# A change to a kernel

A Trainium2 kernel in Tile for eight cores. Each change is traced through the code before it is run; then its result is given, and at the end why.

## The inputs

From the reference program:

~~~python
kernel_name = 'mk_decoder_preln_d1_seqx_r4_80c261'
~~~

The reference program's inputs, by name, type and shape, before any split over the cores:

~~~text
x: bfloat16 [16, 256, 512]
ctx_2048: bfloat16 [16, 256, 512]
L0_attn_w_qkv: bfloat16 [512, 1536]
L0_attn_w_out: bfloat16 [512, 512]
L0_attn_decay_param: bfloat16 [16]
L0_xattn_encoding: bfloat16 [2, 1, 1, 512, 16]
L0_xattn_Wq: bfloat16 [256, 256]
L0_xattn_bq: bfloat16 [256]
L0_xattn_Wk: bfloat16 [256, 256]
L0_xattn_bk: bfloat16 [256]
L0_xattn_Wv: bfloat16 [256, 256]
L0_xattn_bv: bfloat16 [256]
L0_xattn_Wm: bfloat16 [256, 256]
L0_xattn_bm: bfloat16 [256]
L0_ffn_router_w: bfloat16 [8, 512]
L0_ffn_w1: bfloat16 [8, 704, 512]
L0_ffn_w2: bfloat16 [8, 512, 352]
~~~

## The kernel

This version passes the check below. Parts that the changes do not touch are left out, as marked.

~~~python
import concourse.bass as bass
from concourse import mybir
from concourse.libnrt import PhysicalAddress, get_dma_mask_from_physical, logical_to_physical_core_id
F32 = mybir.dt.float32
I32 = mybir.dt.int32
BF16 = mybir.dt.bfloat16
AF = mybir.ActivationFunctionType
ALU = mybir.AluOpType
CH = ("core_a", "core_b", "hbm")
EPS = 1e-5
CAP = 96
IB0 = (0, 128, 224)
def input_shard_spec():
    return {
        "x": (CH, None, None),
        "ctx_2048": (CH, None, None),
        "L0_ffn_w1": (CH, None, None),
        "L0_ffn_w2": (CH, None, None),
    }
def kernel(tc, ins, outs):
    nc = tc.nc
    with (
        tc.sbuf_pool(name="const", bufs=1) as cp,
        tc.sbuf_pool(name="work", bufs=1) as wp,
        tc.psum_pool(name="ps", bufs=1) as pp,
    ):
        Kern(nc, tc, ins, outs[0], cp, wp, pp).build()
class Kern:
    def __init__(self, nc, tc, ins, out, cp, wp, pp):
        self.nc, self.tc, self.ins, self.out = nc, tc, ins, out
        self.cp, self.wp, self.pp = cp, wp, pp
    def big(self, dt=F32, shape=(128, 1024)):
        return self.pp.tile(list(shape), dt, tag="s", bufs=2, name="s")
    def small(self, dt=F32, shape=(128, 512)):
        return self.pp.tile(list(shape), dt, tag="m", bufs=3, name="m")
    def one_bank(self, dt=F32, shape=(128, 512)):
        return self.pp.tile(list(shape), dt, tag="pv", bufs=1, name="pv")
    def bank(self, b):
        return (lambda dt=F32, shape=(128, 512): self.big(dt, shape)) if b == 0 else self.small
    def t2k(self, shape, dt=BF16, name="t"):
        return self.wp.tile(list(shape), dt, name=name, tag="t2k", bufs=10)
    def loads(self):
        nc, ins, cp, wp = self.nc, self.ins, self.cp, self.wp
        b2 = lambda ap: ap.rearrange("(a p) h -> p a h", p=128)
        xc1 = wp.tile([128, 4, 512], BF16, name="xc1", tag="g8", bufs=4)
        self.x_sb = [self.t2k([128, 2, 512], name="x0"), xc1[:, 0:2]]
        self.ctx = [self.t2k([128, 2, 512], name="ctx0"), xc1[:, 2:4]]
        self.wqkv = wp.tile([128, 4, 1536], BF16, name="wqkv", tag="w12", bufs=1)
        self.wnat = [wp.tile([128, 2, 2, 256], BF16, name=f"wnat{i}", tag="att", bufs=3) for i in range(2)]
        self.enc = cp.tile([128, 2, 4, 16], BF16, name="enc")
        self.brow = self.t2k([1, 4, 256], name="brow")
        self.wout = cp.tile([128, 4, 512], BF16, name="wout")
        self.rw = cp.tile([8, 512], BF16, name="rw")
        self.decrow = cp.tile([1, 16], BF16, name="decrow")
        self.w1n = wp.tile([128, 6, 512], BF16, name="w1n", tag="g8", bufs=4)
        self.w2n = wp.tile([128, 4, 352], BF16, name="w2n", tag="g8", bufs=4)
        sy, ac, gp = nc.sync, nc.scalar, nc.gpsimd
        sy.dma_start(out=self.x_sb[0][:], in_=b2(ins["x"][0]))
        sy.dma_start(out=self.decrow[:], in_=ins["L0_attn_decay_param"][:].unsqueeze(0))
        wq = ins["L0_attn_w_qkv"].rearrange("(a p) (w c) -> w p a c", p=128, w=3)
        for w in (1, 0, 2):
            (gp if w == 2 else ac).dma_start(out=self.wqkv[:, :, w * 512:(w + 1) * 512], in_=wq[w])
        for wi, nm in enumerate(("Wk", "Wq", "Wv", "Wm")):
            sy.dma_start(out=self.wnat[wi // 2][:, wi % 2], in_=ins["L0_xattn_" + nm].rearrange("(a p) i -> p a i", p=128))
        sy.dma_start(out=self.ctx[0][:], in_=b2(ins["ctx_2048"][0]))
        for c in range(2):
            sy.dma_start(out=self.enc[:, c], in_=ins["L0_xattn_encoding"][c, 0, 0].rearrange("(a p) d -> p a d", p=128))
        for wi, nm in enumerate(("bk", "bq", "bv", "bm")):
            sy.dma_start(out=self.brow[:, wi, :], in_=ins["L0_xattn_" + nm][:].unsqueeze(0))
        sy.dma_start(out=self.wout[:], in_=ins["L0_attn_w_out"].rearrange("(a p) i -> p a i", p=128))
        sy.dma_start(out=self.x_sb[1], in_=b2(ins["x"][1]))
        sy.dma_start(out=self.ctx[1], in_=b2(ins["ctx_2048"][1]))
        w1 = ins["L0_ffn_w1"][0]
        for g in range(2):
            r0 = g * 352
            sy.dma_start(out=self.w1n[:, g * 3:g * 3 + 2, :], in_=b2(w1[r0:r0 + 256, :]))
            sy.dma_start(out=self.w1n[:, g * 3 + 2, :], in_=w1[r0 + 224:r0 + 352, :])
        sy.dma_start(out=self.w2n[:], in_=ins["L0_ffn_w2"][0].rearrange("(a p) i -> p a i", p=128))
        sy.dma_start(out=self.rw[:], in_=ins["L0_ffn_router_w"][:, :])
    def consts(self):
        nc, cp = self.nc, self.cp
        V, S, G, T = nc.vector, nc.scalar, nc.gpsimd, nc.tensor
        def sel(t, op, base, pattern, cm, fill=0.0):
            G.affine_select(out=t[:], in_=t[:], compare_op=op, fill=fill, base=base, pattern=pattern, channel_multiplier=cm)
        self.ident = cp.tile([128, 128], BF16, name="ident")
        G.memset(self.ident[:], 0.0)
        sel(self.ident, ALU.not_equal, 0, [[-1, 128]], 1, fill=1.0)
        self.hsel = cp.tile([128, 4], BF16, name="hsel")
        G.memset(self.hsel[:], 1.0)
        sel(self.hsel, ALU.is_ge, 0, [[-32, 4]], 1)
        sel(self.hsel, ALU.is_ge, 31, [[32, 4]], -1)
        self.hbc = cp.tile([16, 4, 4, 32], BF16, name="hbc")
        G.memset(self.hbc[:], 1.0)
        sel(self.hbc, ALU.is_equal, 0, [[-4, 4], [-1, 4], [0, 32]], 1)
        self.hmask = cp.tile([128, 8], F32, name="hmask")
        G.memset(self.hmask[:], 1.0)
        sel(self.hmask, ALU.is_ge, 0, [[-16, 8]], 1)
        sel(self.hmask, ALU.is_ge, 15, [[16, 8]], -1)
        self.ones = cp.tile([128, 128], BF16, name="ones")
        G.memset(self.ones[:], 1.0)
        self.tri = cp.tile([128, 128], BF16, name="tri")
        G.memset(self.tri[:], 1.0)
        sel(self.tri, ALU.is_gt, 0, [[1, 128]], -1)
        self.iota = cp.tile([128, CAP], BF16, name="iota")
        G.iota(self.iota[:], pattern=[[1, CAP]], base=0, channel_multiplier=0, allow_small_or_imprecise_dtypes=True)
        self.iota8 = cp.tile([128, 8], F32, name="iota8")
        G.iota(self.iota8[:], pattern=[[1, 8]], base=0, channel_multiplier=0, allow_small_or_imprecise_dtypes=True)
    def decay(self):
        nc, cp = self.nc, self.cp
        V, S, G, T = nc.vector, nc.scalar, nc.gpsimd, nc.tensor
        dec = cp.tile([1, 16], F32, name="dec")
        S.activation(dec[:], self.decrow[:], AF.Exp, scale=-1.0)
        V.tensor_scalar(out=dec[:], in0=dec[:], scalar1=1.0, scalar2=None, op0=ALU.add)
        V.reciprocal(dec[:], dec[:])
        decex = self.t2k([1, 16, 32], F32, name="decex")
        V.tensor_copy(out=decex[:], in_=dec[:].unsqueeze(2).to_broadcast([1, 16, 32]))
        onesf = cp.tile([1, 1], F32, name="onesf")
        V.memset(onesf[:], 1.0)
        dps = self.small()
        for cb in range(4):
            T.matmul(dps[:, cb:cb + 1], lhsT=decex[:, cb * 4:cb * 4 + 4, :].rearrange("p a b -> p (a b)"), rhs=onesf[:],
                     start=True, stop=True)
        self.deccol = cp.tile([128, 4], F32, name="deccol")
        V.tensor_copy(out=self.deccol[:], in_=dps[:, 0:4])
    def layernorm(self, dst, src, log=False):
        V, wp = self.nc.vector, self.wp
        st = wp.tile([128, 2, 6], F32, name="ln_st", bufs=2)
        mv = wp.tile([128, 2, 2], F32, name="ln_mv", bufs=2)
        for tb in range(2):
            V.bn_stats(st[:, tb, :], src[:, tb, :])
            V.bn_aggr(mv[:, tb, :], st[:, tb, :])
        v = wp.tile([128, 2], F32, name="ln_v", bufs=2)
        y = wp.tile([128, 2], F32, name="ln_y", bufs=2)
        V.tensor_scalar(out=v[:], in0=mv[:, :, 1], scalar1=EPS, scalar2=None, op0=ALU.add)
# ... lines 135 to 139 left out
        for tb in range(2):
            V.tensor_scalar(out=dst[:, tb, :], in0=src[:, tb, :], scalar1=mv[:, tb, 0:1], scalar2=y[:, tb:tb + 1],
                            op0=ALU.subtract, op1=ALU.mult)
    def newton(self, y, v, mv):
        V, wp = self.nc.vector, self.wp
        vh = wp.tile([128, 2], F32, name="ln_vh", bufs=2)
        z = wp.tile([128, 2], F32, name="ln_z", bufs=2)
        si = wp.tile([128, 2], I32, name="ln_si", bufs=2)
        V.tensor_scalar(out=vh[:], in0=mv[:, :, 1], scalar1=EPS, scalar2=-0.5, op0=ALU.add, op1=ALU.mult)
        V.tensor_scalar(out=si[:], in0=v[:].bitcast(I32), scalar1=1, scalar2=None, op0=ALU.logical_shift_right)
        V.tensor_scalar(out=y[:].bitcast(I32), in0=si[:], scalar1=-1.0, scalar2=float(0x5F3759DF), op0=ALU.mult, op1=ALU.add)
        c = lambda t, k: t[:, k:k + 1]
        for _ in range(3):
            for k in range(2):
                V.tensor_scalar(out=c(z, k), in0=c(y, k), scalar1=c(y, k), scalar2=c(vh, k), op0=ALU.mult, op1=ALU.mult)
            for k in range(2):
                V.tensor_scalar(out=c(y, k), in0=c(z, k), scalar1=1.5, scalar2=c(y, k), op0=ALU.add, op1=ALU.mult)
    def transpose_rows(self, dst, src, evac, alloc):
        for tb in range(2):
            tp = alloc(BF16)
            for hb in range(4):
                self.nc.tensor.transpose(tp[:, hb * 128:(hb + 1) * 128], src[:, tb, hb * 128:(hb + 1) * 128], self.ident[:])
            evac(dst[:, :, tb * 128:(tb + 1) * 128], tp[:].rearrange("p (a b) -> p a b", a=4))
    def vcopy(self, o, i):
        self.nc.vector.tensor_copy(out=o, in_=i)
    def scopy(self, o, i):
        self.nc.scalar.copy(o, i)
    def stage1(self, b):
        nc, wp = self.nc, self.wp
        V, S, T = nc.vector, nc.scalar, nc.tensor
# ... lines 170 to 176 left out
        W = 2
# ... lines 178 to 182 left out
        def proj(which, w):
            ps = bank()
            for cb in range(W):
                for kb in range(4):
                    c0 = which * 512 + (w + cb) * 128
                    T.matmul(ps[:, cb * 256:(cb + 1) * 256], lhsT=self.wqkv[:, kb, c0:c0 + 128], rhs=xnT[:, kb, :],
                             start=(kb == 0), stop=(kb == 3))
            return ps
        def phi(ps, dst, w):
            S.activation(fl(ex, w), ps[:, 0:n], AF.Exp)
            V.tensor_scalar(out=fl(ex, w), in0=fl(ex, w), scalar1=1.0, scalar2=None, op0=ALU.min)
            V.scalar_tensor_tensor(out=fl(dst, w), in0=ps[:, 0:n], scalar=0.0, in1=fl(ex, w), op0=ALU.max, op1=ALU.add)
        def scan(dst, src, cb):
            V.tensor_tensor_scan(out=dst[:, cb, :], data0=self.deccol[:, cb:cb + 1].to_broadcast([128, 256]),
                                 data1=src[:, cb, :], initial=0.0, op0=ALU.mult, op1=ALU.add)
        tiny = (lambda dt, shape: self.pp.tile(list(shape), dt, tag="pv", bufs=1, name="tiny")) if b == 0 else self.small
        den = None
# ... lines 200 to 208 left out
        den = tiny(F32, (128, 2, 16))
        for tt in range(2):
# ... lines 211 to 213 left out
        dm = wp.tile([128, 2, 16], F32, name="dm", bufs=2)
        V.tensor_scalar(out=dm[:], in0=den[:], scalar1=1e-6, scalar2=None, op0=ALU.max)
        db = wp.tile([128, 2, 16], BF16, name="db", bufs=2)
# ... lines 217 to 220 left out
        V.tensor_tensor(out=fl(kv, 0), in0=vps[:, 0:n], in1=fl(kk, 0), op=ALU.mult)
        yield
        dT = tiny(BF16, (16, 256))
        for tt in range(2):
            T.transpose(dT[:, tt * 128:(tt + 1) * 128], db[:, tt, :], self.ident[:])
        rT = wp.tile([16, 256], BF16, name="rT", bufs=2)
# ... lines 227 to 230 left out
        V.tensor_tensor(out=fl(kv, 2), in0=vps[:, 0:n], in1=fl(kk, 2), op=ALU.mult)
# ... lines 232 to 243 left out
        for tt in range(2):
# ... lines 245 to 250 left out
    def xprep(self):
        nc, cp, wp = self.nc, self.cp, self.wp
        V, S, T = nc.vector, nc.scalar, nc.tensor
        self.wT = cp.tile([128, 3, 2, 256], BF16, name="wT")
# ... lines 255 to 263 left out
        nc.gpsimd.tensor_copy(out=bperm[:].rearrange("p w (h d) -> p w h d", h=16),
                      in_=self.brow[:, 0:3, :].rearrange("p w (d h) -> p w h d", h=16))
        bps = self.small()
        for k in range(3):
            for ot in range(2):
                T.matmul(bps[:, k * 2 + ot:k * 2 + ot + 1], lhsT=bperm[:, k, ot * 128:(ot + 1) * 128], rhs=self.ones[0:1, 0:1],
                         start=True, stop=True)
        self.bcol = cp.tile([128, 6], F32, name="bcol")
        V.tensor_copy(out=self.bcol[:], in_=bps[:, 0:6])
        encr = self.t2k([128, 2, 4, 8, 16], name="encr")
        for c in range(2):
            nc.gpsimd.tensor_copy(out=encr[:, c], in_=self.enc[:, c].unsqueeze(2).to_broadcast([128, 4, 8, 16]))
        ev = encr[:, 1].rearrange("p a h (j two) -> p two (a h) j", two=2)[:, 0]
        nc.gpsimd.tensor_scalar(out=ev, in0=ev, scalar1=-1.0, scalar2=None, op0=ALU.mult)
        self.rope = cp.tile([128, 2, 512], BF16, name="rope")
        for c in range(2):
            tp = self.small(BF16)
            for nb in range(4):
                T.transpose(tp[:, nb * 128:(nb + 1) * 128], encr[:, c, nb].rearrange("p h d -> p (h d)"), self.ident[:])
            S.copy(self.rope[:, c, :], tp[:])
    def xprep2(self):
        nc, cp = self.nc, self.cp
        V, T = nc.vector, nc.tensor
        self.mT = cp.tile([128, 2, 256], BF16, name="mT")
        wmp = self.t2k([128, 2, 256], name="wmp")
        for tb in range(2):
            nc.gpsimd.tensor_copy(out=wmp[:, tb, :].rearrange("p (h d) -> p h d", h=16),
                          in_=self.wnat[1][:, 1, tb, :].rearrange("p (d h) -> p h d", h=16))
        tp = self.small(BF16)
        for ot in range(2):
            for tb in range(2):
                T.transpose(tp[:, ot * 256 + tb * 128: ot * 256 + tb * 128 + 128], wmp[:, tb, ot * 128:(ot + 1) * 128], self.ident[:])
        V.tensor_copy(out=self.mT[:], in_=tp[:].rearrange("p (a b) -> p a b", a=2))
        bvb = cp.tile([128, 2], BF16, name="bvb")
        V.tensor_copy(out=bvb[:], in_=self.bcol[:, 4:6])
        cps = self.small()
        for tb in range(2):
            for ot in range(2):
                T.matmul(cps[:, tb:tb + 1], lhsT=self.mT[:, ot, tb * 128:(tb + 1) * 128], rhs=bvb[:, ot:ot + 1],
                         start=(ot == 0), stop=False)
            T.matmul(cps[:, tb:tb + 1], lhsT=self.brow[:, 3, tb * 128:(tb + 1) * 128], rhs=self.ones[0:1, 0:1], start=False, stop=True)
        self.ccol = cp.tile([128, 2], F32, name="ccol")
        V.tensor_copy(out=self.ccol[:], in_=cps[:, 0:2])
        self.rwT = cp.tile([128, 4, 8], BF16, name="rwT")
        tp = self.small(BF16)
        for hb in range(4):
            T.transpose(tp[:, hb * 8:(hb + 1) * 8], self.rw[:, hb * 128:(hb + 1) * 128], self.ident[0:8, 0:8])
        V.tensor_copy(out=self.rwT[:], in_=tp[:, 0:32].rearrange("p (a b) -> p a b", a=4))
    def rope_proj(self, wi, src, dst, alloc):
        V, S, T = self.nc.vector, self.nc.scalar, self.nc.tensor
        E = self.nc.gpsimd if wi == 0 else V
        swap = [i ^ 1 for i in range(32)]
        for ot in range(2):
            p0 = alloc()
            for ib in range(2):
                T.matmul(p0[:], lhsT=self.wT[:, wi, ib, ot * 128:(ot + 1) * 128], rhs=src[:, ib, :],
                         start=(ib == 0), stop=(ib == 1))
            t0 = self.wp.tile([128, 512], BF16, name="rp0", bufs=2)
            t1 = self.wp.tile([128, 512], BF16, name="rp1", bufs=2)
            t2 = self.wp.tile([128, 512], BF16, name="rp2", bufs=2)
            S.activation(t0[:], p0[:], AF.Identity, bias=self.bcol[:, wi * 2 + ot:wi * 2 + ot + 1])
            V.stream_shuffle(t2[:], t0[:], swap)
            E.tensor_tensor(out=t1[:], in0=t0[:], in1=self.rope[:, 0, :], op=ALU.mult)
            E.tensor_tensor(out=t2[:], in0=t2[:], in1=self.rope[:, 1, :], op=ALU.mult)
            E.tensor_tensor(out=dst[:, ot, :], in0=t1[:], in1=t2[:], op=ALU.add)
            yield
    def kv(self, b):
        nc = self.nc
        self.kr[b] = self.cp.tile([128, 2, 512], BF16, name=f"kr{b}")
        yield from self.rope_proj(0, self.ctx[b], self.kr[b], self.small)
        va = self.cp.tile([128, 4, 16, 17], BF16, name=f"va{b}")
        self.va[b] = va
        nc.gpsimd.memset(va[:, :, :, 16:17], 1.0)
        for mb in range(4):
            vp = self.small()
            for ib in range(2):
                nc.tensor.matmul(vp[:, 0:256], lhsT=self.ctx[b][:, ib, mb * 128:(mb + 1) * 128], rhs=self.wT[:, 2, ib, :],
                                 start=(ib == 0), stop=(ib == 1))
            self.scopy(va[:, mb, :, 0:16], vp[:, 0:256].rearrange("p (h d) -> p h d", h=16))
            if mb % 2:
                yield
    def qproj(self, b):
        xq = self.t2k([128, 2, 512], name="xq")
        self.layernorm(xq, self.x1[:, b * 2:b * 2 + 2], log=(b == 0))
        self.qr[b] = self.cp.tile([128, 2, 512], BF16, name=f"qr{b}")
        yield
        yield from self.rope_proj(1, xq, self.qr[b], self.bank(b))
    def attention(self, b, negmax=None, scratch=None):
        nc, wp = self.nc, self.wp
        V, S, T = nc.vector, nc.scalar, nc.tensor
        kr, qr, va = self.kr[b], self.qr[b], self.va[b]
        att = scratch[0] if scratch else wp.tile([128, 4, 256], BF16, name="att", tag="att", bufs=3)[:, :, :]
        P = {}
        pv = None
        def scores(h):
            km = wp.tile([128, 512], BF16, name="km", bufs=3)
            (nc.gpsimd if h % 2 else V).tensor_scalar(out=km[:], in0=kr[:, h // 8, :], scalar1=self.hmask[:, h % 8:h % 8 + 1], scalar2=None, op0=ALU.mult)
            P[h] = []
            for half in range(2):
                p = wp.tile([128, 2, 512], BF16, name="P", bufs=4)
                sp = self.big()
                for m2 in range(2):
                    mb = half * 2 + m2
                    T.matmul(sp[:, m2 * 512:(m2 + 1) * 512], lhsT=km[:, mb * 128:(mb + 1) * 128], rhs=qr[:, h // 8, :],
                             start=True, stop=(negmax is None))
                    if negmax is not None:
                        T.matmul(sp[:, m2 * 512:(m2 + 1) * 512], lhsT=negmax[0][:, h, :], rhs=negmax[1][:], start=False, stop=True)
                S.activation(p[:].rearrange("p a b -> p (a b)"), sp[:], AF.Exp, scale=0.25)
                P[h].append(p)
        scores(0)
        for h in range(16):
            if h < 15:
                scores(h + 1)
            hh = h % 4
            if hh == 0:
                pv = self.pp.tile([128, 4, 4, 17], F32, tag="pv", bufs=1, name="pv")
            for nb in range(4):
                for mb in range(4):
                    T.matmul(pv[:, nb, hh, :], lhsT=P[h][mb // 2][:, mb % 2, nb * 128:(nb + 1) * 128], rhs=va[:, mb, h, :],
                             start=(mb == 0), stop=(mb == 3))
            del P[h]
            if hh == 3:
                rc = self.rc[:, b, h // 4].rearrange("p (n a) -> p n a", n=4)
                V.reciprocal(rc, pv[:, :, :, 16])
                V.tensor_tensor(out=att[:, :, (h - 3) * 16:(h + 1) * 16].rearrange("p n (a d) -> p n a d", a=4),
                                in0=pv[:, :, :, 0:16], in1=rc.unsqueeze(3).to_broadcast([128, 4, 4, 16]), op=ALU.mult)
            yield
        attT = scratch[1] if scratch else wp.tile([128, 2, 512], BF16, name="attT", tag="att", bufs=3)[:, :, :]
        for ot in range(2):
            tp = self.one_bank(BF16)
            for nb in range(4):
                T.transpose(tp[:, nb * 128:(nb + 1) * 128], att[:, nb, ot * 128:(ot + 1) * 128], self.ident[:])
            V.tensor_copy(out=attT[:, ot, :], in_=tp[:])
        for tt in range(2):
            op = self.one_bank()
            for ot in range(2):
                T.matmul(op[:], lhsT=self.mT[:, ot, tt * 128:(tt + 1) * 128], rhs=attT[:, ot, :], start=(ot == 0), stop=(ot == 1))
            V.scalar_tensor_tensor(out=self.x2[:, b * 2 + tt, :], in0=op[:], scalar=self.ccol[:, tt:tt + 1],
                                   in1=self.x1[:, b * 2 + tt, :], op0=ALU.add, op1=ALU.add)
    def expert_weights(self):
        nc, tc, wp = self.nc, self.tc, self.wp
        V, T = nc.vector, nc.tensor
        mine = wp.tile([128, 4 * 704 + 3 * 512], BF16, name="mine", tag="g8", bufs=4)
        w1v = mine[:, 0:2816].rearrange("p (h i) -> p h i", h=4)
        w2v = mine[:, 2816:4352].rearrange("p (a h) -> p a h", a=3)
        for blk in range(6):
            o = 0 if blk % 3 < 2 else 32
            c0 = (blk // 3) * 352 + IB0[blk % 3]
            tp = self.small(BF16)
            for hb in range(4):
                T.transpose(tp[:, hb * 128:(hb + 1) * 128], self.w1n[:, blk, hb * 128:(hb + 1) * 128], self.ident[:])
            self.scopy(w1v[:, :, c0 + o:c0 + 128], tp[:].rearrange("p (a b) -> p a b", a=4)[:, :, o:128])
            yield
        for ib in range(3):
            tp = self.small(BF16)
            for hb in range(4):
                T.transpose(tp[:, hb * 128:(hb + 1) * 128], self.w2n[:, hb, IB0[ib]:IB0[ib] + 128], self.ident[:])
            nc.scalar.mul(w2v[:, ib, :], tp[:], 0.5)
            yield
        nc.gpsimd.memset(w2v[0:32, 2, :], 0.0)
        every = self.cp.tile([128, 8, 4352], BF16, name="every")
        self.every = every
        with tc.collective(replica_groups=[list(range(8))], shared_outs=[every[:]], sems=1) as cc:
            (recv,) = cc.sems
            inc = cc.remote_dma_broadcast_einops(every[:], mine[:], remote_sem=recv, repeat="R p f -> S p R f")
            cc.wait_inc(recv, inc, acquire=[every[:]])
    def topk(self, b, bank):
        nc, wp = self.nc, self.wp
        V, S, T = nc.vector, nc.scalar, nc.tensor
        xm = self.t2k([128, 2, 512], name="xm")
        self.layernorm(xm, self.x2[:, b * 2:b * 2 + 2])
        yield
        xmT = self.t2k([128, 4, 256], name="xmT")
        self.transpose_rows(xmT, xm, self.vcopy if b == 0 else self.scopy, bank)
        yield
        s = lambda shape, nm, dt=F32: wp.tile(list(shape), dt, name=nm, bufs=2)
        lps = bank(F32, (128, 2, 8))
        for tb in range(2):
            for hb in range(4):
                T.matmul(lps[:, tb, :], lhsT=xmT[:, hb, tb * 128:(tb + 1) * 128], rhs=self.rwT[:, hb, :],
                         start=(hb == 0), stop=(hb == 3))
        lg = s([128, 2, 8], "lg")
        V.tensor_copy(out=lg[:], in_=lps[:])
        m8 = s([128, 2, 8], "m8")
        i8 = s([128, 2, 8], "i8", mybir.dt.uint32)
        for tb in range(2):
            V.max(m8[:, tb, :], lg[:, tb, :])
            V.max_index(i8[:, tb, :], m8[:, tb, :], lg[:, tb, :])
        ix = s([128, 2, 2], "ix")
        V.tensor_copy(out=ix[:], in_=i8[:, :, 0:2])
        e2 = s([128, 2], "e2")
        V.tensor_tensor(out=e2[:], in0=m8[:, :, 1], in1=m8[:, :, 0], op=ALU.subtract)
        S.activation(e2[:], e2[:], AF.Exp)
        w2 = s([128, 2, 2], "w2")
        V.tensor_scalar(out=w2[:, :, 0], in0=e2[:], scalar1=1.0, scalar2=None, op0=ALU.add)
        V.reciprocal(w2[:, :, 0], w2[:, :, 0])
        V.tensor_tensor(out=w2[:, :, 1], in0=w2[:, :, 0], in1=e2[:], op=ALU.mult)
        oh = s([128, 2, 2, 8], "oh")
        V.tensor_tensor(out=oh[:], in0=self.iota8[:].unsqueeze(1).unsqueeze(1).to_broadcast([128, 2, 2, 8]),
                        in1=ix[:].unsqueeze(3).to_broadcast([128, 2, 2, 8]), op=ALU.is_equal)
        yield
        cw = s([128, 2, 8], "cw", BF16)
        ow = s([128, 2, 2, 8], "ow")
        V.tensor_tensor(out=ow[:], in0=oh[:], in1=w2[:].unsqueeze(3).to_broadcast([128, 2, 2, 8]), op=ALU.mult)
        V.tensor_tensor(out=cw[:], in0=ow[:, :, 0], in1=ow[:, :, 1], op=ALU.add)
        self.tk[b] = (xm, xmT, oh, cw)
    def route(self, b):
        nc, wp = self.nc, self.wp
        V, S, T = nc.vector, nc.scalar, nc.tensor
        bank = self.small if b == 0 else self.one_bank
        yield from self.topk(b, bank)
        xm, _, oh, cw = self.tk[b]
        s = lambda shape, nm, dt=F32: wp.tile(list(shape), dt, name=nm, bufs=2)
        mask = s([128, 2, 8], "mask", BF16)
        V.tensor_tensor(out=mask[:], in0=oh[:, :, 0], in1=oh[:, :, 1], op=ALU.add)
# ... lines 479 to 485 left out
        V.tensor_copy(out=self.cnt[:, b], in_=pps[:, 2])
        off = s([128, 2, 8], "off")
        V.tensor_scalar(out=off[:], in0=mask[:], scalar1=-512.0, scalar2=512.0, op0=ALU.mult, op1=ALU.add)
        V.tensor_tensor(out=posx[:], in0=pps[:, 0:2], in1=off[:], op=ALU.add)
        yield
        if b == 0:
            self.rtt = wp.tile([128, 5632], BF16, name="rtt", tag="w12", bufs=1)
            sel = self.rtt[:, 0:1536].rearrange("p (a e c) -> p a e c", a=2, e=8)
        else:
            sel = wp.tile([128, 2, 8, CAP], BF16, name="sel1", bufs=1)[:, :, :, :]
# ... lines 496 to 504 left out
    def weights_back(self, b):
        V, T = self.nc.vector, self.nc.tensor
        _, sel, selw, selT, cw = self.rt[b]
# ... lines 508 to 519 left out
    def slots(self, b):
        self.xg[b] = self.wp.tile([128, 4, 8, CAP], BF16, name="xg", tag="g8", bufs=4)
        self.ye[b] = self.wp.tile([CAP, 8, 512], BF16, name="ye", tag="g8", bufs=4)
    def gather(self, b):
        wp, T = self.wp, self.nc.tensor
# ... lines 525 to 530 left out
        for half in range(2):
# ... lines 532 to 539 left out
    def experts(self, b, es, wide):
        nc, wp = self.nc, self.wp
        V, S, T = nc.vector, nc.scalar, nc.tensor
        xg, ye = self.xg[b], self.ye[b]
        for e in es:
# ... lines 545 to 551 left out
            else:
                gu = [self.small(F32, (128, 3, CAP))[:, :, :] for _ in range(2)]
            for g in range(2):
                for ib in range(3):
# ... lines 556 to 559 left out
            th = wp.tile([128, 3, CAP], F32, name="th", bufs=2)
            S.activation(th[:], gu[0], AF.Tanh, scale=0.5)
            sg = wp.tile([128, 3, CAP], F32, name="sg", bufs=2)
            V.scalar_tensor_tensor(out=sg[:], in0=th[:], scalar=1.0, in1=gu[0], op0=ALU.add, op1=ALU.mult)
            a = wp.tile([128, 3, CAP], BF16, name="a", bufs=2)
            V.tensor_tensor(out=a[:], in0=sg[:], in1=gu[1], op=ALU.mult)
            yp = self.small()
            for ib in range(3):
                T.matmul(yp[0:CAP, :], lhsT=a[:, ib, :], rhs=ew2[:, ib, :], start=(ib == 0), stop=(ib == 2))
            (self.scopy if wide else self.vcopy)(ye[:, e, :], yp[0:CAP, :])
            yield
    def combine(self, b):
        V, T = self.nc.vector, self.nc.tensor
        selT, ye = self.rt[b][3], self.ye[b]
        fin = self.wp.tile([128, 2, 512], BF16, name="fin", tag="att", bufs=3)
        for tb in range(2):
            yo = self.small()
            for e in range(8):
                T.matmul(yo[:], lhsT=selT[:, e, tb * 128:(tb + 1) * 128], rhs=ye[:, e, :], start=(e == 0), stop=(e == 7))
            V.tensor_tensor(out=fin[:, tb, :], in0=yo[:], in1=self.x2[:, b * 2 + tb, :], op=ALU.add)
            yield
        self.fin[b] = fin
    def guard(self):
        nc, tc, wp = self.nc, self.tc, self.wp
        V, T = nc.vector, nc.tensor
        bad = wp.tile([128, 3], F32, name="bad", bufs=1)
        lo = wp.tile([128, 128], F32, name="lo", bufs=1)
        rc = self.rc[:].rearrange("p b g x -> p (b g x)")
        V.tensor_scalar(out=lo[:], in0=rc, scalar1=1e25, scalar2=None, op0=ALU.is_lt)
        V.scalar_tensor_tensor(out=lo[:], in0=rc, scalar=1e-25, in1=lo[:], op0=ALU.is_gt, op1=ALU.mult)
        V.tensor_reduce(out=bad[:, 0:1], in_=lo[:], op=ALU.add, axis=mybir.AxisListType.X)
        V.tensor_scalar(out=bad[:, 0:1], in0=bad[:, 0:1], scalar1=-1.0, scalar2=128.0, op0=ALU.mult, op1=ALU.add)
        ov = wp.tile([128, 16], F32, name="ov", bufs=1)
        V.tensor_scalar(out=ov[:], in0=self.cnt[:].rearrange("p b e -> p (b e)"), scalar1=CAP + 0.5, scalar2=None, op0=ALU.is_gt)
        V.tensor_reduce(out=bad[:, 1:2], in_=ov[:], op=ALU.max, axis=mybir.AxisListType.X)
        badb = wp.tile([128, 2], BF16, name="badb", bufs=1)
        V.tensor_scalar(out=badb[:], in0=bad[:, 0:2], scalar1=0.0, scalar2=None, op0=ALU.is_gt)
        fp = self.one_bank()
        T.matmul(fp[:, 0:1], lhsT=self.ones[:], rhs=badb[:, 0:1], start=True, stop=False)
        T.matmul(fp[:, 0:1], lhsT=self.ones[:], rhs=badb[:, 1:2], start=False, stop=True)
        mine = wp.tile([128, 1], F32, name="flag_mine", bufs=1)
        V.tensor_copy(out=mine[:], in_=fp[:, 0:1])
        self.flags = wp.tile([128, 8, 1], F32, name="flags", bufs=1)
# ... lines 603 to 605 left out
    def any_flag(self):
        flag = self.wp.tile([1, 1], I32, name="flag", bufs=1)
        self.nc.vector.tensor_reduce(out=flag[:], in_=self.flags[0:1].rearrange("p r f -> p (r f)"), op=ALU.max,
                                     axis=mybir.AxisListType.X)
        return self.nc.values_load(flag[0:1, 0:1], min_val=0, max_val=256)
    def redo(self):
        nc, wp = self.nc, self.wp
        V, S, T = nc.vector, nc.scalar, nc.tensor
        scr = wp.tile([128, 6144], BF16, name="scr", tag="w12", bufs=1)
        hrow = scr[0:16, 0:2048].rearrange("p (h n) -> p h n", h=16)
        wb = scr[:, 2048:4096].rearrange("p (e n) -> p e n", e=8)
        atts = (scr[:, 4096:5120].rearrange("p (n d) -> p n d", n=4), scr[:, 5120:6144].rearrange("p (o q) -> p o q", o=2))
        fin = [wp.tile([128, 2, 512], BF16, name="fin", tag="att", bufs=3), self.fin[1]]
        V.tensor_copy(out=hrow, in_=self.ident[0:16, 0:16].unsqueeze(2).to_broadcast([16, 16, 128]))
        for b in range(2):
            nc.sync.dma_start(out=self.x1[:, b * 2:b * 2 + 2, :], in_=self.x1_dram[b])
            mx = wp.tile([128, 4, 16], F32, name="mx", tag="lo", bufs=1)
            for h in range(16):
                km = wp.tile([128, 512], BF16, name="km", bufs=3)
                V.tensor_scalar(out=km[:], in0=self.kr[b][:, h // 8, :], scalar1=self.hmask[:, h % 8:h % 8 + 1], scalar2=None,
                                op0=ALU.mult)
                for nb in range(4):
                    sp = self.small()
                    T.matmul(sp[:], lhsT=self.qr[b][:, h // 8, nb * 128:(nb + 1) * 128], rhs=km[:], start=True, stop=True)
                    V.tensor_reduce(out=mx[:, nb, h:h + 1], in_=sp[:], op=ALU.max, axis=mybir.AxisListType.X)
            nm = wp.tile([128, 4, 16], BF16, name="nm", bufs=1)
            V.tensor_scalar(out=nm[:], in0=mx[:], scalar1=-1.0, scalar2=None, op0=ALU.mult)
            tp = self.small(BF16, (16, 512))
            for nb in range(4):
                T.transpose(tp[:, nb * 128:(nb + 1) * 128], nm[:, nb, :], self.ident[:])
            nmT = wp.tile([16, 512], BF16, name="nmT", tag="km", bufs=3)
            V.tensor_copy(out=nmT[:], in_=tp[:])
            for _ in self.attention(b, (hrow, nmT), atts):
                pass
            for _ in self.topk(b, self.one_bank):
                pass
            xm, xmT, _, cw = self.tk[b]
            cwT = wp.tile([8, 256], BF16, name="cwT", bufs=1)
            tp = self.small(BF16, (8, 256))
            for tb in range(2):
                T.transpose(tp[:, tb * 128:(tb + 1) * 128], cw[:, tb, :], self.ident[:])
            V.tensor_copy(out=cwT[:], in_=tp[:])
            for e in range(8):
                bp = self.small(F32, (128, 256))
                T.matmul(bp[:], lhsT=hrow[0:8, e, :], rhs=cwT[:], start=True, stop=True)
                V.tensor_copy(out=wb[:, e, :], in_=bp[:])
            acc = [self.small() for _ in range(2)]
            for e in range(8):
                ew1 = self.every[:, e, 0:2816].rearrange("p (h i) -> p h i", h=4)
                ew2 = self.every[:, e, 2816:4352].rearrange("p (a h) -> p a h", a=3)
                for ib in range(3):
# ... lines 657 to 661 left out
                    th = wp.tile([128, 256], F32, name="th", bufs=2)
# ... lines 663 to 665 left out
                    a = wp.tile([128, 256], BF16, name="a", bufs=2)
# ... lines 667 to 674 left out
    def send(self, b, tb, fin):
        nc, tc = self.nc, self.tc
        got = self.wp.tile([128, 8, 512], BF16, name="got", tag="g8", bufs=4)
        self.got.append(got)
        with tc.collective(replica_groups=[list(range(8))], shared_outs=[got[:]], sems=1) as cc:
            (recv,) = cc.sems
            inc = cc.remote_dma_broadcast_einops(got[:], fin[:, tb, :], remote_sem=recv, repeat="R p f -> S p R f")
            cc.wait_inc(recv, inc, acquire=[got[:]])
        dst = self.out.rearrange("(r b) (a p) h -> b a p r h", b=2, p=128)[b, tb]
        nc.sync.dma_start(out=dst[:, 0:4], in_=got[:, 0:4])
        nc.scalar.dma_start(out=dst[:, 4:8], in_=got[:, 4:8])
    def send_to_rank0(self, b, fin):
        nc, tc = self.nc, self.tc
        got = self.got[:2]
        with tc.collective(replica_groups=[list(range(8))], shared_outs=[g[:] for g in got], sems=2) as cc:
            for arm in tc.SwitchCoreId([mybir.EngineType.Pool], n=512):
# ... lines 691 to 693 left out
                masks = [get_dma_mask_from_physical(p, phys[0]) for p in phys]
                dst = PhysicalAddress.from_phys(phys[0], node_id=node)
                r = lg - first
                for tb in range(2):
                    cc.remote_dma(got[tb][:, r, :], fin[:, tb, :], remote_sem=cc.sems[tb], pid=dst.pnc,
                                  routing_id=dst.rid, dma_engine_mask=masks[r])
                if r == 0:
                    for tb in range(2):
                        cc.wait_inc(cc.sems[tb], sum(m.bit_count() for m in masks), acquire=[got[tb][:]])
        for tb in range(2):
            dst = self.out.rearrange("(r b) (a p) h -> b a p r h", b=2, p=128)[b, tb]
            nc.sync.dma_start(out=dst[:, 0:4], in_=got[tb][:, 0:4])
            nc.scalar.dma_start(out=dst[:, 4:8], in_=got[tb][:, 4:8])
    def build(self):
        cp = self.cp
        self.x1 = cp.tile([128, 4, 512], F32, name="x1")
        self.x2 = self.x1
        self.x1_dram = self.nc.dram_tensor("x1_spill", [2, 128, 2, 512], F32)
        self.rc = cp.tile([128, 2, 4, 16], F32, name="rc")
        self.cnt = cp.tile([128, 2, 8], F32, name="cnt")
        self.kr, self.va, self.qr = [None] * 2, [None] * 2, [None] * 2
        self.loads()
        self.nc.scalar.preload_act_table_set("natural_log_exp_and_others")
        self.consts()
        self.got = []
        self.rt, self.xg, self.ye, self.back, self.tk, self.fin = ([None] * 2 for _ in range(6))
        seq = lambda *gens: (None for g in gens for _ in g)
        def weave(main, fill, per):
            acc = 0.0
            for _ in main:
                acc += per
                while acc >= 1:
                    acc -= 1
                    next(fill, None)
        def one(fn, *a):
            fn(*a)
            yield
        def drain(g):
            for _ in g:
                pass
        st = self.stage1(0)
        next(st)
        next(st)
        self.decay()
# ... lines 738 to 743 left out
        def pad(g, k):
            for _ in g:
                for _ in range(k):
                    yield
# ... lines 748 to 753 left out
        for tb in range(2):
# ... lines 755 to 762 left out
~~~

## The check

Each version is built for the chip and then run in the instruction-level simulator with its race detector on. The run must end, and the outputs must be finite and agree with the reference within bounds. A version can fail by a data race, a semaphore race, a deadlock, NaN or inf, wrong values, a read of memory that it has not written, or a refusal by the build. The simulator fills memory that was never written with NaN and refuses most reads of bytes that still belong to an earlier tile. Tile gives a tile its slot at its first write; tiles of one tag take their slots in the order in which the code first writes them, while other ready work may be reordered; a deadlock over slots is found when the kernel is built.

## Change 1, to the kernel above

~~~diff
--- before.py
+++ after.py
@@ -46,7 +46,8 @@
         self.x_sb = [self.t2k([128, 2, 512], name="x0"), xc1[:, 0:2]]
         self.ctx = [self.t2k([128, 2, 512], name="ctx0"), xc1[:, 2:4]]
         self.wqkv = wp.tile([128, 4, 1536], BF16, name="wqkv", tag="w12", bufs=1)
-        self.wnat = [wp.tile([128, 2, 2, 256], BF16, name=f"wnat{i}", tag="att", bufs=3) for i in range(2)]
+        wnat = wp.tile([128, 2, 2, 2, 256], BF16, name="wnat", tag="att", bufs=1)
+        self.wnat = [wnat[:, i] for i in range(2)]
         self.enc = cp.tile([128, 2, 4, 16], BF16, name="enc")
         self.brow = self.t2k([1, 4, 256], name="brow")
         self.wout = cp.tile([128, 4, 512], BF16, name="wout")
@@ -96,6 +97,9 @@
         G.memset(self.hmask[:], 1.0)
         sel(self.hmask, ALU.is_ge, 0, [[-16, 8]], 1)
         sel(self.hmask, ALU.is_ge, 15, [[16, 8]], -1)
+        self.oddrow = cp.tile([128, 1], F32, name="oddrow")
+        self.nc.vector.tensor_reduce(out=self.oddrow[:], in_=self.hmask[:].rearrange("p (a b) -> p b a", b=2)[:, 1], op=ALU.max,
+                                     axis=mybir.AxisListType.X)
         self.ones = cp.tile([128, 128], BF16, name="ones")
         G.memset(self.ones[:], 1.0)
         self.tri = cp.tile([128, 128], BF16, name="tri")
@@ -284,23 +288,27 @@
     def xprep2(self):
         nc, cp = self.nc, self.cp
         V, T = nc.vector, nc.tensor
-        self.mT = cp.tile([128, 2, 256], BF16, name="mT")
-        wmp = self.t2k([128, 2, 256], name="wmp")
-        for tb in range(2):
-            nc.gpsimd.tensor_copy(out=wmp[:, tb, :].rearrange("p (h d) -> p h d", h=16),
-                          in_=self.wnat[1][:, 1, tb, :].rearrange("p (d h) -> p h d", h=16))
-        tp = self.small(BF16)
-        for ot in range(2):
+        self.mT = cp.tile([128, 4, 256], BF16, name="mT")
+        wmp = self.t2k([128, 2, 512], name="wmp")
+        nc.gpsimd.memset(wmp[:], 0.0)
+        for tb in range(2):
+            for q in range(4):
+                nc.gpsimd.tensor_copy(
+                    out=wmp[:, tb, q * 128:(q + 1) * 128].rearrange("p (g s d) -> p s g d", g=4, s=2)[:, 0],
+                    in_=self.wnat[1][:, 1, tb, :].rearrange("p (d o g s) -> p o s g d", d=16, o=2, g=4)[:, q // 2, q % 2])
+        tp = self.small(BF16, (128, 1024))
+        for q in range(4):
             for tb in range(2):
-                T.transpose(tp[:, ot * 256 + tb * 128: ot * 256 + tb * 128 + 128], wmp[:, tb, ot * 128:(ot + 1) * 128], self.ident[:])
-        V.tensor_copy(out=self.mT[:], in_=tp[:].rearrange("p (a b) -> p a b", a=2))
-        bvb = cp.tile([128, 2], BF16, name="bvb")
-        V.tensor_copy(out=bvb[:], in_=self.bcol[:, 4:6])
+                T.transpose(tp[:, q * 256 + tb * 128: q * 256 + tb * 128 + 128], wmp[:, tb, q * 128:(q + 1) * 128], self.ident[:])
+        V.tensor_copy(out=self.mT[:], in_=tp[:].rearrange("p (a b) -> p a b", a=4))
+        bvb = cp.tile([128, 2, 2], BF16, name="bvb")
+        V.tensor_copy(out=bvb[:, :, 0], in_=self.bcol[:, 4:6])
+        V.stream_shuffle(bvb[:, :, 1], bvb[:, :, 0], [(i + 16) % 32 for i in range(32)])
         cps = self.small()
         for tb in range(2):
-            for ot in range(2):
-                T.matmul(cps[:, tb:tb + 1], lhsT=self.mT[:, ot, tb * 128:(tb + 1) * 128], rhs=bvb[:, ot:ot + 1],
-                         start=(ot == 0), stop=False)
+            for q in range(4):
+                T.matmul(cps[:, tb:tb + 1], lhsT=self.mT[:, q, tb * 128:(tb + 1) * 128], rhs=bvb[:, q // 2, q % 2:q % 2 + 1],
+                         start=(q == 0), stop=False)
             T.matmul(cps[:, tb:tb + 1], lhsT=self.brow[:, 3, tb * 128:(tb + 1) * 128], rhs=self.ones[0:1, 0:1], start=False, stop=True)
         self.ccol = cp.tile([128, 2], F32, name="ccol")
         V.tensor_copy(out=self.ccol[:], in_=cps[:, 0:2])
@@ -319,20 +327,25 @@
                 T.matmul(p0[:], lhsT=self.wT[:, wi, ib, ot * 128:(ot + 1) * 128], rhs=src[:, ib, :],
                          start=(ib == 0), stop=(ib == 1))
             t0 = self.wp.tile([128, 512], BF16, name="rp0", bufs=2)
-            t1 = self.wp.tile([128, 512], BF16, name="rp1", bufs=2)
             t2 = self.wp.tile([128, 512], BF16, name="rp2", bufs=2)
             S.activation(t0[:], p0[:], AF.Identity, bias=self.bcol[:, wi * 2 + ot:wi * 2 + ot + 1])
             V.stream_shuffle(t2[:], t0[:], swap)
-            E.tensor_tensor(out=t1[:], in0=t0[:], in1=self.rope[:, 0, :], op=ALU.mult)
+            E.tensor_tensor(out=t0[:], in0=t0[:], in1=self.rope[:, 0, :], op=ALU.mult)
             E.tensor_tensor(out=t2[:], in0=t2[:], in1=self.rope[:, 1, :], op=ALU.mult)
-            E.tensor_tensor(out=dst[:, ot, :], in0=t1[:], in1=t2[:], op=ALU.add)
+            E.tensor_tensor(out=dst[:, ot, :], in0=t0[:], in1=t2[:], op=ALU.add)
             yield
     def kv(self, b):
         nc = self.nc
         self.kr[b] = self.cp.tile([128, 2, 512], BF16, name=f"kr{b}")
         yield from self.rope_proj(0, self.ctx[b], self.kr[b], self.small)
-        va = self.cp.tile([128, 4, 16, 17], BF16, name=f"va{b}")
-        self.va[b] = va
+        self.ko[b] = self.cp.tile([128, 2, 512], BF16, name=f"ko{b}")
+        for ot in range(2):
+            nc.gpsimd.tensor_scalar(out=self.ko[b][:, ot, :], in0=self.kr[b][:, ot, :], scalar1=self.oddrow[:], scalar2=None,
+                                    op0=ALU.mult)
+        vap = self.cp.tile([128, 4, 287], BF16, name=f"va{b}")
+        self.va[b] = vap
+        va = vap[:, :, 0:272].rearrange("p m (h c) -> p m h c", c=17)
+        nc.gpsimd.memset(vap[:, :, 272:287], 0.0)
         nc.gpsimd.memset(va[:, :, :, 16:17], 1.0)
         for mb in range(4):
             vp = self.small()
@@ -348,57 +361,64 @@
         self.qr[b] = self.cp.tile([128, 2, 512], BF16, name=f"qr{b}")
         yield
         yield from self.rope_proj(1, xq, self.qr[b], self.bank(b))
-    def attention(self, b, negmax=None, scratch=None):
+    def attention(self, b, negmax=None, attq=None):
         nc, wp = self.nc, self.wp
         V, S, T = nc.vector, nc.scalar, nc.tensor
-        kr, qr, va = self.kr[b], self.qr[b], self.va[b]
-        att = scratch[0] if scratch else wp.tile([128, 4, 256], BF16, name="att", tag="att", bufs=3)[:, :, :]
+        kr, ko, qr, va = self.kr[b], self.ko[b], self.qr[b], self.va[b]
+        if attq is None:
+            attq = wp.tile([128, 4, 512], BF16, name="attq", tag="att", bufs=1)[:, :, :]
         P = {}
-        pv = None
-        def scores(h):
-            km = wp.tile([128, 512], BF16, name="km", bufs=3)
-            (nc.gpsimd if h % 2 else V).tensor_scalar(out=km[:], in0=kr[:, h // 8, :], scalar1=self.hmask[:, h % 8:h % 8 + 1], scalar2=None, op0=ALU.mult)
-            P[h] = []
-            for half in range(2):
+        steps = [(q, mb) for q in range(4) for mb in range(4)]
+        def scores(st):
+            q, mb = st
+            ob, odd = q // 2, q % 2
+            P[st] = []
+            for j in range(2):
                 p = wp.tile([128, 2, 512], BF16, name="P", bufs=4)
                 sp = self.big()
-                for m2 in range(2):
-                    mb = half * 2 + m2
-                    T.matmul(sp[:, m2 * 512:(m2 + 1) * 512], lhsT=km[:, mb * 128:(mb + 1) * 128], rhs=qr[:, h // 8, :],
-                             start=True, stop=(negmax is None))
-                    if negmax is not None:
-                        T.matmul(sp[:, m2 * 512:(m2 + 1) * 512], lhsT=negmax[0][:, h, :], rhs=negmax[1][:], start=False, stop=True)
+                for i in range(2):
+                    g = 2 * j + i
+                    o = sp[:, i * 512:(i + 1) * 512]
+                    if negmax is None:
+                        k = (ko if odd else kr)[g * 32:g * 32 + 16 + 16 * odd, ob, mb * 128:(mb + 1) * 128]
+                        T.matmul(o, lhsT=k, rhs=qr[g * 32:g * 32 + 16 + 16 * odd, ob, :], start=True, stop=True)
+                    else:
+                        h = ob * 8 + 2 * g + odd
+                        km = wp.tile([128, 128], BF16, name="km", tag="rp0", bufs=2)
+                        V.tensor_scalar(out=km[:], in0=kr[:, ob, mb * 128:(mb + 1) * 128], scalar1=self.hmask[:, h % 8:h % 8 + 1],
+                                        scalar2=None, op0=ALU.mult)
+                        T.matmul(o, lhsT=km[:], rhs=qr[:, ob, :], start=True, stop=False)
+                        T.matmul(o, lhsT=negmax[0][:, h, :], rhs=negmax[1][:], start=False, stop=True)
                 S.activation(p[:].rearrange("p a b -> p (a b)"), sp[:], AF.Exp, scale=0.25)
-                P[h].append(p)
-        scores(0)
-        for h in range(16):
-            if h < 15:
-                scores(h + 1)
-            hh = h % 4
-            if hh == 0:
-                pv = self.pp.tile([128, 4, 4, 17], F32, tag="pv", bufs=1, name="pv")
-            for nb in range(4):
-                for mb in range(4):
-                    T.matmul(pv[:, nb, hh, :], lhsT=P[h][mb // 2][:, mb % 2, nb * 128:(nb + 1) * 128], rhs=va[:, mb, h, :],
-                             start=(mb == 0), stop=(mb == 3))
-            del P[h]
-            if hh == 3:
-                rc = self.rc[:, b, h // 4].rearrange("p (n a) -> p n a", n=4)
-                V.reciprocal(rc, pv[:, :, :, 16])
-                V.tensor_tensor(out=att[:, :, (h - 3) * 16:(h + 1) * 16].rearrange("p n (a d) -> p n a d", a=4),
-                                in0=pv[:, :, :, 0:16], in1=rc.unsqueeze(3).to_broadcast([128, 4, 4, 16]), op=ALU.mult)
-            yield
-        attT = scratch[1] if scratch else wp.tile([128, 2, 512], BF16, name="attT", tag="att", bufs=3)[:, :, :]
-        for ot in range(2):
-            tp = self.one_bank(BF16)
-            for nb in range(4):
-                T.transpose(tp[:, nb * 128:(nb + 1) * 128], att[:, nb, ot * 128:(ot + 1) * 128], self.ident[:])
-            V.tensor_copy(out=attT[:, ot, :], in_=tp[:])
+                P[st].append(p)
+        scores(steps[0])
+        pv = None
+        for k, st in enumerate(steps):
+            if k < 15:
+                scores(steps[k + 1])
+            q, mb = st
+            if mb == 0:
+                pv = self.pp.tile([128, 512], F32, tag="pv", bufs=1, name="pv")
+            for g in range(4):
+                h = (q // 2) * 8 + 2 * g + q % 2
+                T.matmul(pv[g * 32:g * 32 + 32, :], lhsT=va[:, mb, h * 17:h * 17 + 32], rhs=P[st][g // 2][:, g % 2, :],
+                         start=(mb == 0), stop=(mb == 3))
+            del P[st]
+            if mb == 3:
+                den = wp.tile([128, 512], F32, name="den", bufs=1)
+                V.reciprocal(den[:], pv[:])
+                V.stream_shuffle(den[:], den[:], [16] * 32)
+                V.tensor_tensor(out=attq[:, q, :], in0=pv[:], in1=den[:], op=ALU.mult)
+                if negmax is None:
+                    r0 = (b * 4 + q) * 16
+                    nc.sync.dma_start(out=self.dens[r0:r0 + 16, :], in_=den[:].rearrange("(g r) n -> r g n", r=32)[16])
+            yield
+        op = [self.small() for _ in range(2)]
+        for q in range(4):
+            for tt in range(2):
+                T.matmul(op[tt][:], lhsT=self.mT[:, q, tt * 128:(tt + 1) * 128], rhs=attq[:, q, :], start=(q == 0), stop=(q == 3))
         for tt in range(2):
-            op = self.one_bank()
-            for ot in range(2):
-                T.matmul(op[:], lhsT=self.mT[:, ot, tt * 128:(tt + 1) * 128], rhs=attT[:, ot, :], start=(ot == 0), stop=(ot == 1))
-            V.scalar_tensor_tensor(out=self.x2[:, b * 2 + tt, :], in0=op[:], scalar=self.ccol[:, tt:tt + 1],
+            V.scalar_tensor_tensor(out=self.x2[:, b * 2 + tt, :], in0=op[tt][:], scalar=self.ccol[:, tt:tt + 1],
                                    in1=self.x1[:, b * 2 + tt, :], op0=ALU.add, op1=ALU.add)
     def expert_weights(self):
         nc, tc, wp = self.nc, self.tc, self.wp
@@ -571,7 +591,9 @@
     def combine(self, b):
         V, T = self.nc.vector, self.nc.tensor
         selT, ye = self.rt[b][3], self.ye[b]
-        fin = self.wp.tile([128, 2, 512], BF16, name="fin", tag="att", bufs=3)
+        if b == 0:
+            self.fins = self.wp.tile([128, 2, 2, 512], BF16, name="fin", tag="att", bufs=1)
+        fin = self.fins[:, b]
         for tb in range(2):
             yo = self.small()
             for e in range(8):
@@ -584,9 +606,8 @@
         V, T = nc.vector, nc.tensor
         bad = wp.tile([128, 3], F32, name="bad", bufs=1)
         lo = wp.tile([128, 128], F32, name="lo", bufs=1)
-        rc = self.rc[:].rearrange("p b g x -> p (b g x)")
-        V.tensor_scalar(out=lo[:], in0=rc, scalar1=1e25, scalar2=None, op0=ALU.is_lt)
-        V.scalar_tensor_tensor(out=lo[:], in0=rc, scalar=1e-25, in1=lo[:], op0=ALU.is_gt, op1=ALU.mult)
+        V.tensor_scalar(out=lo[:], in0=self.dens[:], scalar1=1e25, scalar2=None, op0=ALU.is_lt)
+        V.scalar_tensor_tensor(out=lo[:], in0=self.dens[:], scalar=1e-25, in1=lo[:], op0=ALU.is_gt, op1=ALU.mult)
         V.tensor_reduce(out=bad[:, 0:1], in_=lo[:], op=ALU.add, axis=mybir.AxisListType.X)
         V.tensor_scalar(out=bad[:, 0:1], in0=bad[:, 0:1], scalar1=-1.0, scalar2=128.0, op0=ALU.mult, op1=ALU.add)
         ov = wp.tile([128, 16], F32, name="ov", bufs=1)
@@ -612,16 +633,16 @@
         nc, wp = self.nc, self.wp
         V, S, T = nc.vector, nc.scalar, nc.tensor
         scr = wp.tile([128, 6144], BF16, name="scr", tag="w12", bufs=1)
-        hrow = scr[0:16, 0:2048].rearrange("p (h n) -> p h n", h=16)
+        hrow = scr[:, 0:2048].rearrange("p (h n) -> p h n", h=16)
         wb = scr[:, 2048:4096].rearrange("p (e n) -> p e n", e=8)
-        atts = (scr[:, 4096:5120].rearrange("p (n d) -> p n d", n=4), scr[:, 5120:6144].rearrange("p (o q) -> p o q", o=2))
-        fin = [wp.tile([128, 2, 512], BF16, name="fin", tag="att", bufs=3), self.fin[1]]
-        V.tensor_copy(out=hrow, in_=self.ident[0:16, 0:16].unsqueeze(2).to_broadcast([16, 16, 128]))
+        attq = scr[:, 4096:6144].rearrange("p (q n) -> p q n", q=4)
+        fin = self.fin
+        V.tensor_copy(out=hrow, in_=self.ident[:, 0:16].unsqueeze(2).to_broadcast([128, 16, 128]))
         for b in range(2):
             nc.sync.dma_start(out=self.x1[:, b * 2:b * 2 + 2, :], in_=self.x1_dram[b])
             mx = wp.tile([128, 4, 16], F32, name="mx", tag="lo", bufs=1)
             for h in range(16):
-                km = wp.tile([128, 512], BF16, name="km", bufs=3)
+                km = wp.tile([128, 512], BF16, name="km", tag="rp0", bufs=2)
                 V.tensor_scalar(out=km[:], in0=self.kr[b][:, h // 8, :], scalar1=self.hmask[:, h % 8:h % 8 + 1], scalar2=None,
                                 op0=ALU.mult)
                 for nb in range(4):
@@ -633,9 +654,10 @@
             tp = self.small(BF16, (16, 512))
             for nb in range(4):
                 T.transpose(tp[:, nb * 128:(nb + 1) * 128], nm[:, nb, :], self.ident[:])
-            nmT = wp.tile([16, 512], BF16, name="nmT", tag="km", bufs=3)
-            V.tensor_copy(out=nmT[:], in_=tp[:])
-            for _ in self.attention(b, (hrow, nmT), atts):
+            nmT = wp.tile([128, 512], BF16, name="nmT", tag="rp2", bufs=2)
+            V.memset(nmT[:], 0.0)
+            V.tensor_copy(out=nmT[0:16, :], in_=tp[:])
+            for _ in self.attention(b, (hrow, nmT), attq):
                 pass
             for _ in self.topk(b, self.one_bank):
                 pass
@@ -709,9 +731,9 @@
         self.x1 = cp.tile([128, 4, 512], F32, name="x1")
         self.x2 = self.x1
         self.x1_dram = self.nc.dram_tensor("x1_spill", [2, 128, 2, 512], F32)
-        self.rc = cp.tile([128, 2, 4, 16], F32, name="rc")
+        self.dens = cp.tile([128, 128], F32, name="dens")
         self.cnt = cp.tile([128, 2, 8], F32, name="cnt")
-        self.kr, self.va, self.qr = [None] * 2, [None] * 2, [None] * 2
+        self.kr, self.ko, self.va, self.qr = ([None] * 2 for _ in range(4))
         self.loads()
         self.nc.scalar.preload_act_table_set("natural_log_exp_and_others")
         self.consts()
~~~

### Trace

1. Hunks in order.
 - `wnat`: one tile [128,2,2,2,256], tag `att`, `bufs=1`, two views.
 - `oddrow`: VectorE max over the odd columns of `hmask`.
 - `xprep2`: `mT` becomes [128,4,256], `wmp` [128,2,512] zero-filled then filled by quarter, `bvb` gains a shuffled copy.
 - `rope_proj`: `t1` goes, product in place in `t0`.
 - `kv`: adds `ko` and the padded `vap` [128,4,287].
 - `attention`: four-head quarters, K=16/32 scores, transposed PV output in `pv`, `den`, a DMA into `dens`, tail on two `small` tiles.
 - `combine`: `fins` under `att`.
 - `guard`: reads `dens`.
 - `redo`: wider `hrow` and `nmT`, new `km` tags, `attq` scratch.
 - `build`: `dens` and `ko` replace `rc`.

2. Is `oddrow` right? `"p (a b) -> p b a", b=2` then `[:, 1]` picks columns 1, 3, 5, 7. Partition 16 lies in head 1 and gets 1; partition 0 gets 0; partition 112 lies in head 7 and gets 1. The producers are the preceding GpSimd selects on the same tile, which Tile tracks. Correct.

3. `xprep2` by hand. Wm's column is `d*16+h`, and `(d o g s)` gives h = 8o+2g+s. For q=0, g=0, s=0 this is head 0; for q=1, g=2 it is head 5; for q=3, g=3 it is head 15. Source and destination are both [128,4,16]. The destination columns are g*32+d, and columns g*32+16..31 keep the memset zero. `tp` is 1024 bf16 = 2048 bytes, one bank. For the bias, odd q needs rows g*32+16+d moved to g*32+d, which `(i + 16) % 32` does. Garbage in the upper half rows meets zero weights. In `cps`, group tb=0 finishes before tb=1's `first_mm` clears bits, so its data stays. The arithmetic holds.

4. `rope_proj`: `V.stream_shuffle(t2[:], t0[:], swap)` reads `t0` before the in-place multiply, and that multiply has identical input and output patterns. Tile orders the GpSimd write after VectorE's read when `E` is GpSimd. This one closes.

5. Score matmuls. Even q uses `kr[g*32:g*32+16]`, odd q uses `ko[g*32:g*32+32]` with the even-head rows multiplied by 0. Bases 0, 32, 64, 96 are the row-tile positions the Trainium skill allows on its tensor engine page. Could different row tiles share a bank? `sp` spans two banks, i picks one each, and j takes a fresh `big` slot; reuse waits for the Exp that reads the old slot. No bank is shared by two concurrent row tiles.

6. PV matmuls. Output `pv[g*32:g*32+32, :]` is 512 fp32, one bank, and each g has its own quadrant. At mb=0, `start` clears only bank × quadrant, so g=1's start does not harm g=0's sum. At mb=3 all four stop. `lhsT` columns: h=0 takes 0..31, h=14 takes 238..269, h=15 takes 255..286, inside 287. Bounds are sound.

7. What do the 32 output rows hold? Row 16 is the ones column, hence the denominator. Rows 17..31 are the next head's first 15 value columns. For h=15 they come from columns 272..286, which `nc.gpsimd.memset(vap[:, :, 272:287], 0.0)` sets to exactly zero. Head 15 is q=3, g=3, so pv partitions 113..127 are four accumulated sums of finite P times 0: exactly 0.0.

8. Who reads those rows? `V.reciprocal(den[:], pv[:])` covers all 128 partitions. At q=3 it takes the reciprocal of 0.0 on partitions 113..127, columns 0..511, for both b: inf is written into `den`. Does a later line close it? `V.stream_shuffle(den[:], den[:], [16] * 32)` overwrites each quadrant with its row 16, so partitions 96..127 become the finite 1/denominator. Then pv*den is 0 on 113..127, and `mT` is zero there too. The inf therefore does not reach `attq`, `dens` or an output, but it does exist in `den`, and is part of the shuffle's input operand. It is an inf on the way, on every schedule, independent of the inputs. For other quarters rows 17..31 are ordinary value sums, nonzero except by accident, with finite reciprocals.

9. Is the `dens` DMA sound? `r0 = (b*4+q)*16` runs 0, 16, ..., 112, so eight writes cover 128 rows. The source is partitions 16, 48, 80, 112 × 512 = 2048 elements, the destination 16 × 128 = 2048. Dim 0 alone steps partitions. `guard` counts elements only, so the layout is irrelevant. The two shapes differ, [16,128] against [4,512]; the printed lines do not show whether the builder insists on equal shapes. `den` has one slot, and the next reciprocal waits for this DMA's read under Tile.

10. Slots of `att` with `bufs=1`: `wnat`, `attq`(0), `attq`(1), `fins`, each 4096 bytes. `attq`(0)'s first write waits for xprep and `xprep2` reads of `wnat`, which do not depend on `attq`. `fins` waits for the tail matmuls of attention(1), which need two of three `small` slots; `combine(0)` holds `yo` slots until `fins` can be written. Whether `combine(0)` is woven into attention(1) is decided in left-out lines of `build`, so this stays undecided.

11. Space: `ko` +4096, the two `va` +240, `mT` +1024, `den` +2048; `att` −2048, `km` −3072, `rp1` −2048. Growth is a few hundred bytes and the total cannot be formed.

12. `redo`: `nmT` is zeroed over 128 rows before rows 0..15 are written, `hrow` rows 16..127 come from identity columns 0..15 and are zero, and `km`/`nmT` fit the `rp0`/`rp2` sizes. `fin = self.fin` holds views that `send` can slice. Parts of `redo` are left out; the printed ones agree.

13. Weighing: layouts, banks and indices are consistent. The strongest finding is the certain reciprocal of exact zero at q=3 of the first attention, which precedes any `fins` slot problem. The results would still be right, so a pass remains possible if an inf overwritten in scratch is not noticed. The forecast is inf on the way, with the builder's view of the DMA shapes and the unseen weave as lesser risks.

Verdict before the run: it produces NaN or inf (chance of passing: 33 in 100).

### Result

The version produced NaN or inf.

~~~text
concourse.bass_interp.WorkerFailure: Worker process crashed during simulation: 1 (exit code 1), 5 (exit code 1), 7 (exit code 1)
Worker 1 raised bass_rust.NonfiniteError: den_1073 has 7680 nonfinite elements, 11.71875%
(The other workers' errors are in this exception's `raised`, and on stderr.)
~~~

## Trying a fix

Step 8 found it: the message's 7680 nonfinite elements in `den_1073` are 15 partitions × 512 columns, 11.71875% of 128 × 512. The repair must reciprocate only denominators, so row 16 is spread first; a nonzero pad would still reciprocate signed value sums.

~~~diff
--- before.py
+++ after.py
@@ -407,6 +407,7 @@
             if mb == 3:
                 den = wp.tile([128, 512], F32, name="den", bufs=1)
-                V.reciprocal(den[:], pv[:])
+                V.tensor_copy(out=den[:], in_=pv[:])
                 V.stream_shuffle(den[:], den[:], [16] * 32)
+                V.reciprocal(den[:], den[:])
                 V.tensor_tensor(out=attq[:, q, :], in0=pv[:], in1=den[:], op=ALU.mult)
                 if negmax is None:
~~~

After the shuffle every row of `den` holds its quadrant's row 16, a positive sum of exponentials, so the reciprocal is finite wherever that sum is. The product and the rows sent to `dens` keep their values. No tile or space is added, only one copy per quarter. The build already accepted the slots and the DMA shapes; what remains is a race or wrong values after the first `q` = 3, not yet reached in the failing workers. Chance of passing: 82 in 100.

The patched version passed the check.

The run met no nonfinite value and no later failure; the patch was not run on a chip. By the code it cures the fault for `redo` too, which calls `attention`. "must reciprocate only denominators" is too strong: a pad of 1.0 would also remove the exact zeros. "finite wherever that sum is" also needs a sum that is not zero.

## Why change 1 failed

The rule comes from the message and step 8: `NonfiniteError` can be raised for a scratch tile too, not only for outputs, when its nonfinite elements are part of an instruction's input operand, here the shuffle's. That the shuffle itself then overwrites them does not help.

Before the change the reciprocal read `pv[:, :, :, 16]` alone, the column that the ones in `va` fill with denominators, and there was no zero padding to reach it.

On a chip these infs would be overwritten before any use, and only the checker objects.

The trace in hindsight. The forecast was right, and steps 7 and 8 decided it. One clause of step 13 is false: the reciprocal does not come before a slot problem of `fins`, because a deadlock over slots is found when the kernel is built, before any instruction is simulated. This version reached the simulation, so it had no such deadlock. Step 10 (slots of `att`) rested on left-out lines of `build` and step 12 on left-out parts of `redo`. The patched version keeps `fins`, `bufs=1` and the unequal `dens` DMA shapes, so its pass shows that they cause neither a build refusal nor a slot deadlock; whether the `redo` path ran there is not shown.

To carry over. When a reciprocal is widened to a whole tile that also holds padding or neighbouring rows, work out which rows are exactly zero, since an inf in scratch that is part of a later instruction's input operand can fail the check even if that instruction overwrites it.
